# A change to a kernel

A Trainium2 kernel in raw Bass. Each change is traced through the code before it is run; then its result is given, and at the end why.

## The inputs

From the reference program:

~~~python
kernel_name = 'mk_adj_ffn_d1_adj_r2_55b7b3'
_drawn_inputs = setup_inputs
def setup_inputs(seed: int=0):
    np.random.seed(seed)
    _w = jnp.asarray
    def _rec_inputs():
        import jax
        import jax.numpy as jnp
        _gk = jax.random.key(seed)
        x = 7.22e-05 + 1 * jax.random.normal(jax.random.fold_in(_gk, 1), (1354, 512), jnp.float32)
        _a = jax.random.bernoulli(jax.random.fold_in(_gk, 2), 0.0014771, (1354, 1354))
        _a = jnp.logical_or(_a, jnp.swapaxes(_a, -1, -2))
        _a = jnp.logical_or(_a, jnp.eye(1354, dtype=bool))
        adj = _a.astype(jnp.int32)
        return (x, adj)
    x, adj = _rec_inputs()
    def _L0_gnn_setup():
        import jax, jax.numpy as jnp
        import numpy as np
        N = 4096
        F_IN = 512
        F_OUT = 512
        ALPHA = 0.2
        NEG_INF = -9000000000000000.0
        key = jax.random.key(seed)
        k0, k1, k2, k3, k4 = jax.random.split(key, 5)
        input = jax.random.normal(k0, (N, F_IN), dtype=jnp.float32)
        W = jax.random.normal(k1, (F_IN, F_OUT), dtype=jnp.float32) * np.sqrt(2.0 / (F_IN + F_OUT)).astype(np.float32)
        a1 = jax.random.normal(k2, (F_OUT, 1), dtype=jnp.float32) * 0.05
        a2 = jax.random.normal(k3, (F_OUT, 1), dtype=jnp.float32) * 0.05
        adj = jax.random.randint(k4, (N, N), 0, 2, dtype=jnp.int32)
        return {'input': input, 'adj': adj, 'W': W, 'a1': a1, 'a2': a2}
    _L0_gnn_all = _L0_gnn_setup()
    _L0_gnn_in = {k: v for k, v in _L0_gnn_all.items() if k in ('W', 'a1', 'a2')}
    del _L0_gnn_all
    def _L0_ffn_setup():
        import jax, jax.numpy as jnp
        import numpy as np
        key = jax.random.key(seed)
        ks = jax.random.split(key, 5)
        B, T, D, E = (4, 1024, 512, 8)
        inputs = jax.random.normal(ks[0], (B, T, D), dtype=jnp.float32)
        Wr = jax.random.normal(ks[1], (D, E), dtype=jnp.float32) * 0.02
        br = jnp.zeros((E,), dtype=jnp.float32)
        W1 = jax.random.normal(ks[2], (E, D, D), dtype=jnp.float32) * 0.02
        b1 = jnp.zeros((E, D), dtype=jnp.float32)
        W2 = jax.random.normal(ks[3], (E, D, D), dtype=jnp.float32) * 0.02
        b2 = jnp.zeros((E, D), dtype=jnp.float32)
        return {'inputs': inputs, 'Wr': Wr, 'br': br, 'W1': W1, 'b1': b1, 'W2': W2, 'b2': b2}
    _L0_ffn_all = _L0_ffn_setup()
    _L0_ffn_in = {k: v for k, v in _L0_ffn_all.items() if k in ('Wr', 'br', 'W1', 'b1', 'W2', 'b2')}
    del _L0_ffn_all
    return {'x': x, 'adj': adj, 'L0_gnn_W': _L0_gnn_in['W'], 'L0_gnn_a1': _L0_gnn_in['a1'], 'L0_gnn_a2': _L0_gnn_in['a2'], 'L0_ffn_Wr': _L0_ffn_in['Wr'], 'L0_ffn_br': _L0_ffn_in['br'], 'L0_ffn_W1': _L0_ffn_in['W1'], 'L0_ffn_b1': _L0_ffn_in['b1'], 'L0_ffn_W2': _L0_ffn_in['W2'], 'L0_ffn_b2': _L0_ffn_in['b2']}
def setup_inputs(seed=0):
    import zlib
    import numpy as np
    out = dict(_drawn_inputs(seed))
    spreads = {'L0_ffn_br': (0.0, 0.517), 'L0_ffn_b1': (0.0, 0.8), 'L0_ffn_b2': (0.0, 0.41)}
    factors = {'L0_ffn_Wr': 2.811, 'L0_ffn_W1': 8.0, 'L0_ffn_W2': 5.857}
    for name, (base, spread) in spreads.items():
        noise = np.random.default_rng([zlib.crc32(name.encode()), seed]).standard_normal(out[name].shape)
        drawn = base * np.exp(spread * noise) if base else spread * noise
        out[name] = jnp.asarray(drawn.astype(out[name].dtype))
    for name, factor in factors.items():
        out[name] = (out[name] * factor).astype(out[name].dtype)
    return out
~~~

## The kernel

This version passes the check below. Parts that the changes do not touch are left out, as marked.

~~~python
from contextlib import ExitStack
import concourse.bass as bass
from concourse import mybir
ALU = mybir.AluOpType
ACT = mybir.ActivationFunctionType
AX = mybir.AxisListType
F32 = mybir.dt.float32
F32R = mybir.dt.float32r
BF16 = mybir.dt.bfloat16
I32 = mybir.dt.int32
U32 = mybir.dt.uint32
P = 128
MASKED = -9e15
SLOPE = 0.2
EPS = 1e-5
LEAST = -3.0e38
def gat_moe(nc, x, adj, W, a1, a2, Wr, br, W1, b1, W2, b2, out):
    N, D = x.shape
    E = Wr.shape[1]
    KC = D // P
    NT = (N + P - 1) // P
# ... lines 22 to 27 left out
    FCOL = 6
    H0 = D // 2
    WC = D + 2
    BANKS3 = (0, 4, 8, NT)
    assert D == 512 and E == 8 and P < CAP <= 2 * P and CAP == 2 * HALF and NT == 11 and TAIL < P
    x1_d = nc.dram_tensor("x1_rows", [N, ROW], F32).ap()
    def rows(t):
        return TAIL if isinstance(t, int) and t == NT - 1 else P
    def there(t, n=NT):
        return not isinstance(t, int) or 0 <= t < n
    with ExitStack() as ctx:
        def sb(name, shape, dt=F32):
            return ctx.enter_context(nc.sbuf_tensor(name, shape, dt))
        def sem(name):
            return ctx.enter_context(nc.semaphore(name))
# ... lines 43 to 49 stand in the diff
        xt_hi = sb("xt_hi", [P, 2, KC, P], F32R)
        xt_lo = sb("xt_lo", [P, 2, KC, P], F32R)
# ... lines 52 to 57 left out
        w12 = sb("w12", [P, 4, KC, D])
        w1_s, w2_s = w12[:, 0:2, :, :], w12[:, 2:4, :, :]
        xn = w12[:, :, :, :].rearrange("p i c n -> p (i c) n")[:, 0:NT, :]
        ident = sb("ident", [P, P])
        upto = sb("upto", [P, P], BF16)
# ... lines 63 to 69 stand in the diff
        half = sb("half", [P, 1])
        rev_e = sb("rev_e", [P, E])
# ... lines 72 to 74 left out
        mv = sb("mv", [P, NT, 2])
        ve = sb("ve", [P, NT])
        rstd = sb("rstd", [P, NT])
        shift = sb("shift", [P, NT])
        stat2 = sb("stat2", [P, 6])
        ve2 = sb("ve2", [P, 1])
        f12 = sb("f12", [P, NT, 2])
# ... lines 82 to 89 left out
        lmax = sb("lmax", [P, NT])
# ... lines 91 to 95 left out
        gate = sb("gate", [P, NT])
        onehot = sb("onehot", [P, NT, E], BF16)
# ... lines 98 to 105 stand in the diff
        arg = [adj_s[:, i, :].bitcast(F32) for i in range(3)]
# ... lines 107 to 113 stand in the diff
                for i in range(2)]
        gate_s = sb("gate_s", [P, 2, E])
# ... lines 116 to 119 left out
        banks = [ctx.enter_context(nc.psum_tensor(f"bank{i}", [P, 512], F32)) for i in range(8)]
        xt_ps = (banks[0], banks[1])
        h_ps = ((banks[2], banks[3]), (banks[4], banks[5]))
        row_ps, b_ps = (banks[6], banks[7], banks[1]), banks[0]
# ... lines 124 to 127 left out
        gx_ps, hid_ps, eo_ps, y_ps = ((banks[0], banks[1]), (banks[2], banks[3]),
                                      (banks[4], banks[5]), (banks[6], banks[7]))
        s_x = [sem(f"s_xin{t}") for t in range(NT)]
        s_w = [sem(f"s_w{c}") for c in range(KC)]
        s_a = [sem("s_a1"), sem("s_a2")]
        s_small, s_bias = sem("s_small"), sem("s_bias")
        s_adj = [sem(f"s_adj{i}") for i in range(3)]
        s_w1 = [sem("s_w1_0"), sem("s_w1_1")]
        s_w2 = [sem("s_w2_0"), sem("s_w2_1")]
        s_const, s_fill, s_held = sem("s_const"), sem("s_fill"), sem("s_held")
        s_stat, s_mv, s_ve, s_rstd, s_xn = (sem(n) for n in ("s_stat", "s_mv", "s_ve", "s_rstd", "s_xn"))
# ... lines 139 to 146 stand in the diff
        s_low, s_arg, s_prob, s_rinv = (sem(n) for n in ("s_low", "s_arg", "s_prob", "s_rinv"))
        s_pt = [sem(f"s_pt{b}") for b in range(3)]
        s_phi = [sem(f"s_phi{b}") for b in range(3)]
        s_plo = [sem(f"s_plo{b}") for b in range(3)]
        s_o, s_relu, s_x1 = sem("s_o"), sem("s_relu"), sem("s_x1")
        s_out = [sem("s_out0"), sem("s_out1")]
        s_stat2, s_mv2, s_ve2, s_rstd2, s_xn2 = (
            sem(n) for n in ("s_stat2", "s_mv2", "s_ve2", "s_rstd2", "s_xn2"))
        s_x2t, s_x2, s_logit = sem("s_x2t"), sem("s_x2"), sem("s_logit")
        s_lg, s_lmax, s_below, s_first, s_firstm, s_onehot = (
            sem(n) for n in ("s_lg", "s_lmax", "s_below", "s_first", "s_firstm", "s_onehot"))
        s_expl, s_zsum, s_gate, s_what = (sem(n) for n in ("s_expl", "s_zsum", "s_gate", "s_what"))
        s_post, s_posm, s_pos, s_slot, s_slots = (
            sem(n) for n in ("s_post", "s_posm", "s_pos", "s_slot", "s_slots"))
        s_src, s_gates, s_emp, s_dest, s_scale, s_xg = (
            sem(n) for n in ("s_src", "s_gates", "s_emp", "s_dest", "s_scale", "s_xg"))
        s_gt, s_gxt, s_hidv, s_eol, s_eov = (sem(n) for n in ("s_gt", "s_gxt", "s_hidv", "s_eol", "s_eov"))
        s_hid, s_eo, s_y, s_fin = (sem(n) for n in ("s_hid", "s_eo", "s_y", "s_fin"))
        s_x1g = [sem(f"s_x1g{e}") for e in range(E)]
        s_end = [sem("s_end0"), sem("s_end1")]
        def landed(t, par, each=16):
            return (t - par) * (each // 2) + each
        def after(eng, sem_, t, lag):
            if not isinstance(t, int) or t >= lag:
                eng.wait_ge(sem_, t - (lag - 1))
# ... lines 172 to 190 left out
        def _(sp):
            def load_x(t):
                R = rows(t)
                sp.dma_start(x_all[0:R, t, 0:D], x[t * P:t * P + R, :]).then_inc(s_x[t], 16)
            load_x(0)
# ... lines 196 to 201 stand in the diff
            sp.dma_start(br_b[:, :], br.partition_broadcast(P)).then_inc(s_small, 16)
            def load_adj(t):
                R = rows(t)
                if t >= 3:
                    sp.wait_ge(s_prob, t - 2)
                sp.dma_start(adj_s[0:R, t % 3, :], adj[t * P:t * P + R, :]).then_inc(s_adj[t % 3], 16)
            def store_out(t):
                R = rows(t)
                sp.wait_ge(s_x1, t + 1)
                sp.dma_start(out[t * P:t * P + R, :], x_all[0:R, t, 0:D]).then_inc(s_out[t % 2], 16)
            def store_x1(t):
                R = rows(t)
                sp.wait_ge(s_rstd2, t + 1)
                sp.dma_start(x1_d[t * P:t * P + R, :], x_all[0:R, t, :]).then_inc(s_out[t % 2], 16)
            def load_w1(e, par):
                v1 = W1[e, :, :] if isinstance(e, int) else W1[bass.ds(e, 1), :, :].rearrange("a k n -> (a k) n")
                after_halves(sp, s_hid, e, 2)
                sp.dma_start(w1_s[:, par, :, :], v1.rearrange("(c p) n -> p c n", p=P)).then_inc(s_w1[par], 16)
            def load_w2(e, par):
                v2 = W2[e, :, :] if isinstance(e, int) else W2[bass.ds(e, 1), :, :].rearrange("a k n -> (a k) n")
                after_halves(sp, s_eo, e, 2)
                sp.dma_start(w2_s[:, par, :, :], v2.rearrange("(c p) n -> p c n", p=P)).then_inc(s_w2[par], 16)
# ... lines 224 to 228 left out
            for t in range(-2, NT + 1):
# ... lines 230 to 235 left out
                if t == 1:
                    sp.wait_ge(s_xt, NT)
                    sp.wait_ge(s_dot, NT - FCOL)
                if 1 <= t <= 4:
                    (load_w1, load_w2)[(t - 1) % 2]((t - 1) // 2, (t - 1) // 2)
            sweep(sp, load_expert, 0, 0, E, start=2)
            sp.wait_ge(s_end[0], 32 * (E // 2))
            sp.wait_ge(s_end[1], 32 * (E // 2))
        @block.gpsimd
        def _(pool):
# ... lines 246 to 257 stand in the diff
            pool.iota(token1[:, :], pattern=[[P, NT]], base=1, channel_multiplier=1,
                      allow_small_or_imprecise_dtypes=True).then_inc(s_const, 1)
            pool.iota(place1[:, :], pattern=[[1, CAP]], base=1, channel_multiplier=0,
                      allow_small_or_imprecise_dtypes=True).then_inc(s_const, 1)
# ... lines 262 to 282 stand in the diff
                pool.wait_ge(s_relu, t + 1)
                pool.tensor_tensor(x_all[0:R, t, 0:D], x_all[0:R, t, 0:D], relu_s[0:R, :], ALU.add).then_inc(s_x1, 1)
            def power2(t):
                R = rows(t)
                pool.wait_ge(s_ve2, t + 1)
                pool.tensor_tensor(x_all[0:R, t, D + 1:D + 2], ve2[0:R, :], half[0:R, :], ALU.pow).then_inc(s_rstd2, 1)
            pool.wait_ge(s_const, 8)
# ... lines 290 to 316 left out
            for e in range(E - 2, E):
                scatter_out(e)
# ... lines 319 to 337 stand in the diff
                for j in range(2):
                    ins = act.activation(h_hi[0:R, t, j * H0:(j + 1) * H0], h_ps[par][j][0:R, 0:H0], ACT.Copy)
                ins.then_inc(s_hhi, 1)
            def f2_sum(t):
                R = rows(t)
                n = t - FCOL
                act.wait_ge(s_dot, n + 1)
# ... lines 345 to 365 stand in the diff
                for b in range(3):
# ... lines 367 to 410 stand in the diff
                act.wait_ge(s_rinv, t + 1)
                after(act, s_x1, t, 1)
                act.activation(relu_s[0:R, :], o_ps[par][0:R, :], ACT.Relu, scale=rinv[0:R, par, :]
                               ).then_inc(s_relu, 1)
            def p_high(t, par, b):
                R = rows(t)
                act.wait_ge(s_pt[b], t + 1)
                after(act, s_o, t, 2)
                k0, k1 = BANKS3[b], BANKS3[b + 1]
                v = (pt_ps if t else pt0_ps)[b][:, 0:(k1 - k0) * P].rearrange("p (k n) -> p k n", n=P)
                if b < 2:
                    act.activation(pt_hi[:, par, k0:k1, 0:R], v[:, :, 0:R], ACT.Copy).then_inc(s_phi[b], 1)
                else:
                    act.activation(pt_hi[:, par, k0:k1 - 1, 0:R], v[:, 0:k1 - k0 - 1, 0:R], ACT.Copy)
                    act.activation(pt_hi[0:TAIL, par, k1 - 1, 0:R], v[0:TAIL, k1 - k0 - 1, 0:R], ACT.Copy
                                   ).then_inc(s_phi[b], 1)
            def low_slope(t):
                R = rows(t)
                act.wait_ge(s_off, 2 * (t + 1))
                after(act, s_arg, t, 1)
                act.activation(score2[0:R, :], arg[t % 3][0:R, :], ACT.Identity, scale=SLOPE,
                               bias=off_b[0:R, t % 2, :]).then_inc(s_low, 1)
            def exps(t):
                R, par = rows(t), t % 2
                act.wait_ge(s_arg, t + 1)
                after(act, s_pt[2], t, 2)
                after(act, s_rinv, t, 2)
                act.activation(prob[0:R, par, :], arg[t % 3][0:R, :], ACT.Exp,
                               accum_out=rsum[0:R, par, :]).then_inc(s_prob, 1)
            def x2_copy(t, par):
# ... lines 441 to 443 left out
                act.activation(x2t[:, par, :, 0:R], v[:, :, 0:R], ACT.Copy).then_inc(s_x2, 1)
            def exp_below(b):
                t0, t1 = BATCH[b]
# ... lines 447 to 463 stand in the diff
            low_slope(2)
            p_high(1, 1, 0)
            p_high(1, 1, 1)
            exps(2)
            p_high(1, 1, 2)
            low_slope(3)
            for t in range(1, NT - 1):
# ... lines 471 to 475 left out
                if t + 2 < NT:
                    exps(t + 2)
# ... lines 478 to 503 left out
            def eo_bias_low(e, par):
                act.wait_ge(s_eo, e * 2 + 1)
                after_halves(act, s_y, e, 2)
                for c in range(KC // 2):
                    ins = act.activation(eo_t[par][:, c, :], eo_ps[0][:, c * CAP:(c + 1) * CAP],
                                         ACT.Identity, bias=b_cols[:, 1, bass.ds(e * KC + c, 1)])
# ... lines 510 to 516 left out
                if there(e, E):
                    eo_bias_low(e, par)
# ... lines 519 to 536 stand in the diff
            def h_low(t):
                R, par = rows(t), t % 2
                dve.wait_ge(s_hhi, t + 1)
                for j in range(2):
# ... lines 541 to 583 stand in the diff
            stats(7)
            stats(8)
            x_low(5)
            h_low(3)
            stats(9)
            stats(10)
            x_low(6)
            h_low(4)
            x_low(7)
            h_low(5)
            def penalty(t):
                R = rows(t)
                adj_in(dve, t)
                dve.tensor_scalar(arg[t % 3][0:R, :], adj_s[0:R, t % 3, :], 0.0, MASKED,
                                  ALU.is_le, ALU.mult).then_inc(s_pen, 1)
# ... lines 599 to 603 left out
            def offsets(t):
# ... lines 605 to 607 left out
                dve.tensor_tensor(zmax[0:R, i, :], fmax[0:R, i, :], f1t, ALU.add).then_inc(s_zmax, 1)
# ... lines 609 to 613 left out
                dve.tensor_tensor(off_a[0:R, i, :], f1t, rmax[0:R, i, :], ALU.subtract).then_inc(s_off, 1)
                dve.scalar_tensor_tensor(off_b[0:R, i, :], f1t, SLOPE, rmax[0:R, i, :], ALU.mult,
                                         ALU.subtract).then_inc(s_off, 1)
            def argument(t):
                R = rows(t)
                dve.wait_ge(s_low, t + 1)
                dve.scalar_tensor_tensor(arg[t % 3][0:R, :], arg[t % 3][0:R, :], off_a[0:R, t % 2, :],
                                         score2[0:R, :], ALU.add, ALU.max).then_inc(s_arg, 1)
# ... lines 622 to 626 left out
            def p_low(t, par, b):
# ... lines 628 to 631 left out
                if b < 2:
                    dve.tensor_tensor(pt_lo[:, par, k0:k1, 0:R], v[:, :, 0:R],
                                      pt_hi[:, par, k0:k1, 0:R].bitcast(F32), ALU.subtract).then_inc(s_plo[b], 1)
# ... lines 635 to 640 left out
            def residual(t):
                R = rows(t)
                dve.wait_ge(s_relu, t + 1)
                dve.tensor_tensor(x_all[0:R, t, 0:D], x_all[0:R, t, 0:D], relu_s[0:R, :], ALU.add).then_inc(s_x1, 1)
            def stats2(t, par):
                R = rows(t)
                dve.wait_ge(s_x1, t + 1)
                dve.bn_stats(stat2[0:R, :], x_all[0:R, t, 0:D]).then_inc(s_stat2, 1)
            def variance2(t, par):
                R = rows(t)
                hold(dve, s_stat2, t + 1)
                dve.bn_aggr(x_all[0:R, t, D:D + 2], stat2[0:R, :]).then_inc(s_mv2, 1)
                dve.wait_ge(s_mv2, t + 1)
                dve.tensor_scalar(ve2[0:R, :], x_all[0:R, t, D + 1:D + 2], EPS, None, ALU.add).then_inc(s_ve2, 1)
            def normal2(t, par):
# ... lines 656 to 658 left out
                dve.tensor_scalar(xn2[0:R, par, :], x_all[0:R, t, 0:D], x_all[0:R, t, D:D + 1],
                                  x_all[0:R, t, D + 1:D + 2], ALU.subtract, ALU.mult).then_inc(s_xn2, 1)
            def biased(t):
                R = rows(t)
                dve.wait_ge(s_logit, t + 1)
                dve.tensor_tensor(logit[0:R, t, :], logit_ps[0:R, 0:E], br_b[0:R, :], ALU.add).then_inc(s_lg, 1)
            def choose(b):
# ... lines 666 to 669 left out
                dve.tensor_reduce(lmax[:, t0:t1], logit[:, t0:t1, :], AX.X, ALU.max).then_inc(s_lmax, 1)
                dve.wait_ge(s_lmax, b + 1)
                dve.tensor_tensor(below[:, t0:t1, :], logit[:, t0:t1, :],
                                  lmax[:, t0:t1].unsqueeze(2).broadcast_to(by_e), ALU.subtract).then_inc(s_below, 1)
# ... lines 674 to 683 left out
            def token_and_gate(b):
# ... lines 685 to 687 left out
                dve.tensor_reduce(zsum[:, t0:t1], expl[:, t0:t1, :], AX.X, ALU.add).then_inc(s_zsum, 1)
# ... lines 689 to 694 left out
                dve.tensor_tensor(what[:, t0:t1, :, 1], onehot[:, t0:t1, :],
                                  gate[:, t0:t1].unsqueeze(2).broadcast_to(by_e), ALU.mult).then_inc(s_what, 1)
            def places(b):
# ... lines 698 to 700 left out
                dve.tensor_tensor(posm[:, t0:t1, :], pos_ps[b][:, 0:n * E].rearrange("p (t e) -> p t e", t=n),
                                  onehot[:, t0:t1, :], ALU.mult).then_inc(s_posm, 1)
                dve.wait_ge(s_posm, b + 1)
                dve.tensor_reduce(pos[:, t0:t1], posm[:, t0:t1, :], AX.X, ALU.add).then_inc(s_pos, 1)
                dve.wait_ge(s_pt[2], NT)
                dve.wait_ge(s_pos, b + 1)
                dve.tensor_tensor(slot_is[:, t0:t1, :], place1[:, :].unsqueeze(1).broadcast_to([P, n, CAP]),
                                  pos[:, t0:t1].unsqueeze(2).broadcast_to([P, n, CAP]), ALU.is_equal
                                  ).then_inc(s_slot, 1)
            def sources():
                token = [slots_ps[j][0:HALF, 0:2 * E].rearrange("p (e k) -> p e k", k=2)[:, :, 0] for j in range(2)]
                gates = [slots_ps[j][0:HALF, 0:2 * E].rearrange("p (e k) -> p e k", k=2)[:, :, 1] for j in range(2)]
                for j in range(2):
                    dve.wait_ge(s_slots, j + 1)
                    dve.tensor_scalar(src[0:HALF, j, :], token[j], 1.0, -1.0, ALU.max, ALU.add).then_inc(s_src, 1)
                for j in range(2):
                    dve.tensor_copy(gate_s[0:HALF, j, :], gates[j]).then_inc(s_gates, 1)
                    dve.tensor_scalar(emp[0:HALF, j, :], token[j], 1.0, float(NOWHERE), ALU.is_lt,
                                      ALU.mult).then_inc(s_emp, 1)
                for j in range(2):
                    dve.wait_ge(s_emp, j + 1)
# ... lines 722 to 727 stand in the diff
            scores(0)
# ... lines 729 to 735 stand in the diff
            scores(1)
            offsets(1)
            p_low(0, 0, 0)
# ... lines 739 to 746 stand in the diff
            offsets(2)
            p_low(1, 1, 0)
            p_low(1, 1, 1)
            argument(2)
            sum_inverse(1, 1)
            penalty(3)
            scores(3)
            offsets(3)
            dve.wait_ge(s_const, 8)
# ... lines 756 to 793 left out
            def prepare(e):
# ... lines 795 to 801 left out
                dve.tensor_tensor(scale_s[0:HALF, par, :], x1_g[e][0:HALF, :, D + 1], gate_s[0:HALF, :, e],
                                  ALU.mult).then_inc(s_scale, 1)
                dve.wait_ge(s_scale, e + 1)
                for j in range(2):
                    dve.tensor_scalar(xg[0:HALF, par, j, :], x1_g[e][0:HALF, j, 0:D], x1_g[e][0:HALF, j, D:D + 1],
                                      scale_s[0:HALF, par, j:j + 1], ALU.subtract, ALU.mult).then_inc(s_xg, 1)
# ... lines 808 to 815 left out
            def final(e):
                for j in range(2):
                    dve.wait_ge(s_y, e * 2 + j + 1)
                    dve.wait_ge(s_xg, e * 2 + j + 1)
                    v = x1_g[e][0:HALF, j, 0:D]
                    dve.scalar_tensor_tensor(v, y_ps[j][0:HALF, :], gate_s[0:HALF, j, e:e + 1], v,
                                             ALU.mult, ALU.add).then_inc(s_fin, 1)
# ... lines 823 to 829 left out
                if e < E:
                    eo_bias_high(e)
# ... lines 832 to 880 stand in the diff
                        o = (t - BANKS3[b]) * P
                        ins = pe.matmul(row_ps[b][:, o:o + R], f12[0:R, t, 1:2].broadcast_to([R, P]),
                                        ident[0:R, 0:R], start=True, stop=True)
                    ins.then_inc(s_row, 1)
            def p_turn(t, par, b):
                R = rows(t)
# ... lines 887 to 893 stand in the diff
                else:
                    pe.wait_ge(s_plo[b], t)
                for k in range(BANKS3[b], BANKS3[b + 1]):
                    K = rows(k)
                    o = (k - BANKS3[b]) * P
# ... lines 899 to 901 left out
            def attend(t, par, b):
                R = rows(t)
                pe.wait_ge(s_plo[b], t + 1)
# ... lines 905 to 911 stand in the diff
                        ins = pe.matmul(o_ps[par][0:R, :], p[0:K, par, k, 0:R], h[0:K, k, :],
                                        start=(k == 0 and n == 0), stop=(k == NT - 1 and n == 2))
                if b == 2:
                    ins.then_inc(s_o, 1)
            def x2_turn(t, par):
                R = rows(t)
                pe.wait_ge(s_xn2, t + 1)
                after(pe, s_x2, t, 1)
                for c in range(KC):
                    ins = pe.transpose(x2_ps[:, c * P:c * P + R], xn2[0:R, par, c * P:(c + 1) * P],
# ... lines 922 to 949 left out
            def dispatch(b):
# ... lines 951 to 956 left out
                for j in range(2):
# ... lines 958 to 961 left out
                                        start=(t == 0), stop=(t == NT - 1))
# ... lines 963 to 989 stand in the diff
            ins.then_inc(s_bt, 1)
# ... lines 991 to 995 left out
            pe.wait_ge(s_const, 8)
# ... lines 997 to 1047 left out
            def out_turn(e, par):
                after_halves(pe, s_fin, e, 1)
                for half_, done in ((0, s_eol), (1, s_eov)):
                    pe.wait_ge(done, e + 1)
                    for j in range(2):
                        for c in range(half_ * KC // 2, (half_ + 1) * KC // 2):
                            ins = pe.transpose(y_ps[j][0:HALF, c * P:(c + 1) * P],
# ... lines 1055 to 1058 left out
            def expert(e, par):
# ... lines 1060 to 1062 left out
                    in_turn(e + 1, 1 - par)
                if there(e - 1, E):
# ... lines 1065 to 1074 stand in the diff
            spin(4)
            sweep(pe, expert, 1, 1, E, start=0)
# ... lines 1077 to 1094 left out
~~~

## The check

Each version is built for the chip and then run in the instruction-level simulator with its race detector on. The run must end, and the outputs must be finite and agree with the reference within bounds. A version can fail by a data race, a semaphore race, a deadlock, NaN or inf, wrong values, a read of memory that it has not written, or a refusal by the build. The simulator fills memory that was never written with NaN and refuses most reads of bytes that still belong to an earlier tile.

## Change 1, to the kernel above

~~~diff
--- before.py
+++ after.py
@@ -43,7 +43,7 @@
         x_all = sb("x_all", [P, NT, ROW])
         h_hi = sb("h_hi", [P, NT, D], F32R)
         h_lo = sb("h_lo", [P, NT, D], F32R)
-        w_raw = sb("w_raw", [P, KC, D])
+        w_raw = sb("w_raw", [P, KC, WC])
         w_hi = sb("w_hi", [P, KC, WC], F32R)
         w_lo = sb("w_lo", [P, KC, WC], F32R)
         x2t = sb("x2t", [P, 2, KC, P])
@@ -63,7 +63,6 @@
         ones = sb("ones", [P, P], BF16)
         vecs = sb("vecs", [P, 4, D])
         a_b, wa2_b = (vecs[:, 0, :], vecs[:, 1, :]), vecs[:, 2, :]
-        wa = sb("wa", [P, 2, KC])
         wr_s = sb("wr_s", [P, KC, E])
         br_b = sb("br_b", [P, E])
         b_cols = sb("b_cols", [P, 2, E * KC])
@@ -98,8 +97,8 @@
         what = sb("what", [P, NT, E, 2])
         posm = sb("posm", [P, NT, E])
         pos = sb("pos", [P, NT])
-        relu_s = w_raw[:, 0, :]
-        xn2 = w_raw[:, 2:4, :]
+        relu_s = w_raw[:, 0, 0:D]
+        xn2 = w_raw[:, 2:4, 0:D]
         b_rows = w_raw[0:E * KC, 1, 0:2 * P].rearrange("q (j p) -> q j p", j=2)
         dot = prob[:, 1, 0:2 * D].rearrange("p (i n) -> p i n", i=2)
         junks = [v[:, i * D:(i + 1) * D] for v in (prob[:, 0, :], prob[:, 1, :], score2, f2b) for i in range(2)]
@@ -107,7 +106,7 @@
         slot_is = prob[:, :, :].rearrange("p i n -> p (i n)")[:, 0:NT * CAP].rearrange("p (t n) -> p t n", t=NT)
         x1_g = [v[:, :, :].rearrange("p t n -> p (t n)")[:, i * 2 * ROW:(i + 1) * 2 * ROW].rearrange(
             "p (j n) -> p j n", j=2) for v, n in ((wide, 2), (vecs, 1), (x_all, E - 3)) for i in range(n)]
-        xg = w_raw[:, :, :].rearrange("p (i j) n -> p i j n", i=2)
+        xg = w_raw[:, :, 0:D].rearrange("p (i j) n -> p i j n", i=2)
         gx_t = [prob[:, i, 0:KC * CAP].rearrange("p (c n) -> p c n", c=KC) for i in range(2)]
         hid = [adj_s[:, i, 0:KC * CAP].bitcast(F32).rearrange("p (c n) -> p c n", c=KC) for i in range(2)]
         eo_t = [adj_s[:, i, KC * CAP:2 * KC * CAP].bitcast(F32).rearrange("p (c n) -> p c n", c=KC)
@@ -139,8 +138,9 @@
         s_shift, s_dot = sem("s_shift"), sem("s_dot")
         s_f2, s_xt, s_xhi, s_xlo = (sem(n) for n in ("s_f2", "s_xt", "s_xhi", "s_xlo"))
         s_h, s_hhi, s_hlo = (sem(n) for n in ("s_h", "s_hhi", "s_hlo"))
-        s_wa, s_whi, s_wa1, s_wlo, s_wa2t, s_wa2b = (
-            sem(n) for n in ("s_wa", "s_whi", "s_wa1", "s_wlo", "s_wa2t", "s_wa2b"))
+        s_xn0 = sem("s_xn0")
+        s_wa, s_whi, s_wlo, s_wa2t, s_wa2b = (
+            sem(n) for n in ("s_wa", "s_whi", "s_wlo", "s_wa2t", "s_wa2b"))
         s_row, s_f2b, s_bt, s_bc = (sem(n) for n in ("s_row", "s_f2b", "s_bt", "s_bc"))
         s_pen, s_fmax, s_zmax, s_rmax, s_off = (
             sem(n) for n in ("s_pen", "s_fmax", "s_zmax", "s_rmax", "s_off"))
@@ -196,6 +196,7 @@
             load_x(1)
             for a, i in ((a1, 0), (a2, 1)):
                 sp.dma_start(a_b[i], a.rearrange("n o -> (n o)").partition_broadcast(P)).then_inc(s_a[i], 16)
+            sp.wait_ge(s_w[0], 16)
             for t in range(2, NT):
                 load_x(t)
             sp.dma_start(wr_s[:, :, :], Wr.rearrange("(c p) e -> p c e", p=P)).then_inc(s_small, 16)
@@ -246,12 +247,12 @@
             pool.memset(ident[:, :], 0.0).then_inc(s_fill, 1)
             pool.memset(upto[:, :], 1.0).then_inc(s_fill, 1)
             pool.memset(half[:, :], -0.5).then_inc(s_const, 1)
+            pool.memset(ones[:, :], 1.0).then_inc(s_const, 1)
             pool.wait_ge(s_fill, 2)
             pool.affine_select(out=ident[:, :], in_=ident[:, :], compare_op=ALU.not_equal, fill=1.0,
                                base=0, pattern=[[-1, P]], channel_multiplier=1).then_inc(s_const, 1)
             pool.affine_select(out=upto[:, :], in_=upto[:, :], compare_op=ALU.is_ge, fill=0.0,
                                base=0, pattern=[[1, P]], channel_multiplier=-1).then_inc(s_const, 1)
-            pool.memset(ones[:, :], 1.0).then_inc(s_const, 1)
             pool.memset(logit[:, :, :], 0.0).then_inc(s_const, 1)
             pool.iota(rev_e[:, :], pattern=[[-1, E]], base=E, channel_multiplier=0,
                       allow_small_or_imprecise_dtypes=True).then_inc(s_const, 1)
@@ -262,21 +263,28 @@
             pool.wait_ge(s_const, 1)
             def power(t):
                 R = rows(t)
+                pool.wait_ge(s_mv, t + 1)
+                pool.tensor_scalar(ve[0:R, t:t + 1], mv[0:R, t, 1:2], EPS, None, ALU.add).then_inc(s_ve, 1)
                 pool.wait_ge(s_ve, t + 1)
                 pool.tensor_tensor(rstd[0:R, t:t + 1], ve[0:R, t:t + 1], half[0:R, :], ALU.pow).then_inc(s_rstd, 1)
-                pool.wait_ge(s_rstd, t + 1)
-                pool.tensor_scalar(shift[0:R, t:t + 1], mv[0:R, t, 0:1], -1.0, rstd[0:R, t:t + 1], ALU.mult,
-                                   ALU.mult).then_inc(s_shift, 1)
+                if t > 0:
+                    pool.wait_ge(s_rstd, t + 1)
+                    pool.tensor_scalar(shift[0:R, t:t + 1], mv[0:R, t, 0:1], -1.0, rstd[0:R, t:t + 1], ALU.mult,
+                                       ALU.mult).then_inc(s_shift, 1)
             def f2_product(t):
                 R = rows(t)
                 n = t - FCOL
-                pool.wait_ge(s_xn, t + 1)
+                pool.wait_ge(s_xn, t)
                 pool.wait_ge(s_wa2b, 1)
                 after(pool, s_f2, n, 2)
                 pool.tensor_tensor(dot[0:R, n % 2, :], xn[0:R, t, :], wa2_b[0:R, :], ALU.mult).then_inc(s_dot, 1)
-            for t in range(NT):
+            for t in range(NT - 2):
                 power(t)
-            for t in range(FCOL, NT):
+            f2_product(FCOL)
+            f2_product(FCOL + 1)
+            for t in range(NT - 2, NT):
+                power(t)
+            for t in range(FCOL + 2, NT):
                 f2_product(t)
             def residual(t):
                 R = rows(t)
@@ -319,19 +327,25 @@
         @block.scalar
         def _(act):
             for c in range(KC):
-                act.dma_start(w_raw[:, c, :], W[c * P:(c + 1) * P, :]).then_inc(s_w[c], 16)
+                act.dma_start(w_raw[:, c, 0:D], W[c * P:(c + 1) * P, :]).then_inc(s_w[c], 16)
+            act.wait_ge(s_const, 1)
+            act.activation(lmax[:, 0:1], half[:, :], ACT.Identity)
             def normal(t):
                 R = rows(t)
                 act.wait_ge(s_x[t], 16)
-                act.wait_ge(s_shift, t + 1)
+                act.wait_ge(s_shift, t)
                 act.activation(xn[0:R, t, :], x_all[0:R, t, 0:D], ACT.Identity, scale=rstd[0:R, t:t + 1],
                                bias=shift[0:R, t:t + 1]).then_inc(s_xn, 1)
             def x_high(t):
                 R, par = rows(t), t % 2
                 act.wait_ge(s_xt, t + 1)
-                after(act, s_h, t, 2)
                 src_ = xt_ps[par][:, :].rearrange("p (c n) -> p c n", c=KC)
-                act.activation(xt_hi[:, par, :, 0:R], src_[:, :, 0:R], ACT.Copy).then_inc(s_xhi, 1)
+                if t < 2:
+                    act.activation(x2t[:, par, :, 0:R], src_[:, :, 0:R], ACT.Copy).then_inc(s_xhi, 1)
+                else:
+                    if t >= 4:
+                        act.wait_ge(s_h, t - 1)
+                    act.activation(xt_hi[:, par, :, 0:R], src_[:, :, 0:R], ACT.Copy).then_inc(s_xhi, 1)
             def h_high(t):
                 R, par = rows(t), t % 2
                 act.wait_ge(s_h, t + 1)
@@ -345,21 +359,18 @@
                 act.activation(dot[0:R, n % 2, :], dot[0:R, n % 2, :], ACT.Copy,
                                accum_out=f12[0:R, t, 1:2]).then_inc(s_f2, 1)
             def w_high(j):
+                c0, c1 = ((0, H0), (H0, WC))[j]
                 for c in range(KC):
                     act.wait_ge(s_w[c], 16)
-                    if j == 1:
-                        ins = act.activation(w_hi[:, c, H0 + 2:WC], w_raw[:, c, H0:D], ACT.Copy)
-                    else:
-                        ins = act.activation(w_hi[:, c, 0:H0], w_raw[:, c, 0:H0], ACT.Copy)
-                ins.then_inc(s_whi, 1)
-            def wa_high():
-                act.wait_ge(s_wa, 2 * KC)
-                act.activation(w_hi[:, :, H0:H0 + 2], wa[:, :, :].rearrange("p i c -> p c i"), ACT.Copy).then_inc(s_wa1, 1)
+                if j == 1:
+                    act.wait_ge(s_wa, 2 * KC)
+                act.activation(w_hi[:, :, c0:c1], w_raw[:, :, c0:c1], ACT.Copy).then_inc(s_whi, 1)
             def wa2_copy():
                 act.wait_ge(s_wa2t, 1)
                 act.activation(wa2_b[:, :], row_ps[0][:, :], ACT.Copy).then_inc(s_wa2b, 1)
             def bias_rows():
-                act.wait_ge(s_wlo, 3)
+                act.wait_ge(s_wlo, 2)
+                act.wait_ge(s_h, 2)
                 act.dma_start(b_rows[:, 0, :], b1.rearrange("e (c p) -> (e c) p", p=P)).then_inc(s_bias, 16)
                 act.dma_start(b_rows[:, 1, :], b2.rearrange("e (c p) -> (e c) p", p=P)).then_inc(s_bias, 16)
             def f2_rows():
@@ -367,44 +378,44 @@
                     lo, hi = BANKS3[b] * P, min(BANKS3[b + 1] * P, N)
                     act.wait_ge(s_row, b + 1)
                     act.activation(f2b[:, lo:hi], row_ps[b][:, 0:hi - lo], ACT.Copy).then_inc(s_f2b, 1)
-            normal(0)
+            x_high(0)
             normal(1)
-            w_high(1)
-            x_high(0)
             w_high(0)
             x_high(1)
+            w_high(1)
             normal(2)
-            wa_high()
             normal(3)
             x_high(2)
             h_high(0)
+            x_high(3)
+            h_high(1)
             wa2_copy()
             bias_rows()
             normal(4)
-            x_high(3)
-            h_high(1)
+            x_high(4)
+            h_high(2)
             normal(5)
             normal(6)
-            x_high(4)
-            h_high(2)
+            x_high(5)
+            h_high(3)
             normal(7)
             normal(8)
-            x_high(5)
-            h_high(3)
+            x_high(6)
+            h_high(4)
             f2_sum(6)
             normal(9)
+            f2_sum(7)
             normal(10)
-            x_high(6)
-            h_high(4)
-            f2_sum(7)
-            f2_sum(8)
             x_high(7)
             h_high(5)
+            f2_sum(8)
             f2_sum(9)
+            x_high(8)
+            h_high(6)
             f2_sum(10)
             f2_rows()
-            x_high(8)
-            h_high(6)
+            x_high(9)
+            h_high(7)
             def relu_out(t, par):
                 R = rows(t)
                 act.wait_ge(s_o, t + 1)
@@ -447,17 +458,15 @@
                 act.wait_ge(s_below, b + 1)
                 act.activation(expl[:, t0:t1, :], below[:, t0:t1, :], ACT.Exp).then_inc(s_expl, 1)
             low_slope(0)
-            x_high(9)
-            h_high(7)
-            exps(0)
             x_high(10)
             h_high(8)
-            low_slope(1)
+            exps(0)
             for b in range(3):
                 p_high(0, 0, b)
+            low_slope(1)
             h_high(9)
+            exps(1)
             h_high(10)
-            exps(1)
             act.wait_ge(s_bt, 1)
             act.activation(b_cols[:, :, :], b_ps[:, 0:2 * E * KC].rearrange("p (j n) -> p j n", j=2),
                            ACT.Copy).then_inc(s_bc, 1)
@@ -519,18 +528,27 @@
             sweep(act, expert, 0, 1, E)
         @block.vector
         def _(dve):
-            def stats(t):
+            def spread(t):
                 R = rows(t)
                 dve.wait_ge(s_x[t], 16)
                 dve.bn_stats(stat[0:R, t, :], x_all[0:R, t, 0:D]).then_inc(s_stat, 1)
+            def moments(t):
+                R = rows(t)
                 dve.wait_ge(s_stat, t + 1)
                 dve.bn_aggr(mv[0:R, t, :], stat[0:R, t, :]).then_inc(s_mv, 1)
-                dve.wait_ge(s_mv, t + 1)
-                dve.tensor_scalar(ve[0:R, t:t + 1], mv[0:R, t, 1:2], EPS, None, ALU.add).then_inc(s_ve, 1)
+            def stats(t):
+                spread(t)
+                moments(t)
+            def normal_first():
+                dve.wait_ge(s_mv, 1)
+                dve.wait_ge(s_rstd, 1)
+                dve.tensor_scalar(xn[:, 0, :], x_all[:, 0, 0:D], mv[:, 0, 0:1], rstd[:, 0:1], ALU.subtract,
+                                  ALU.mult).then_inc(s_xn0, 1)
             def x_low(t):
                 R, par = rows(t), t % 2
                 dve.wait_ge(s_xhi, t + 1)
-                after(dve, s_h, t, 2)
+                if t >= 4:
+                    dve.wait_ge(s_h, t - 1)
                 v = xt_ps[par][:, :].rearrange("p (c n) -> p c n", c=KC)
                 dve.tensor_tensor(xt_lo[:, par, :, 0:R], v[:, :, 0:R], xt_hi[:, par, :, 0:R].bitcast(F32),
                                   ALU.subtract).then_inc(s_xlo, 1)
@@ -541,43 +559,35 @@
                     dve.tensor_tensor(h_lo[0:R, t, j * H0:(j + 1) * H0], h_ps[par][j][0:R, 0:H0],
                                       h_hi[0:R, t, j * H0:(j + 1) * H0].bitcast(F32), ALU.subtract)
                 k = 2 if t < FCOL else 1
-                dve.tensor_copy(f12[0:R, t, 0:k], h_ps[par][0][0:R, H0:H0 + k]).then_inc(s_hlo, 1)
+                dve.tensor_copy(f12[0:R, t, 0:k], h_ps[par][1][0:R, H0:H0 + k]).then_inc(s_hlo, 1)
             def dots(i):
                 dve.wait_ge(s_a[i], 16)
                 for c in range(KC):
                     dve.wait_ge(s_w[c], 16)
-                    dve.tensor_tensor_reduce(junks[i * KC + c], w_raw[:, c, :], a_b[i], 1.0, 0.0, ALU.mult,
-                                             ALU.add, wa[:, i, c:c + 1]).then_inc(s_wa, 1)
+                    dve.tensor_tensor_reduce(junks[i * KC + c], w_raw[:, c, 0:D], a_b[i], 1.0, 0.0, ALU.mult,
+                                             ALU.add, w_raw[:, c, D + i:D + i + 1]).then_inc(s_wa, 1)
             def w_low(j):
-                dve.wait_ge(s_whi, 2 - j)
-                if j == 1:
-                    ins = dve.tensor_tensor(w_lo[:, :, H0 + 2:WC], w_raw[:, :, H0:D],
-                                            w_hi[:, :, H0 + 2:WC].bitcast(F32), ALU.subtract)
-                else:
-                    ins = dve.tensor_tensor(w_lo[:, :, 0:H0], w_raw[:, :, 0:H0], w_hi[:, :, 0:H0].bitcast(F32),
-                                            ALU.subtract)
-                ins.then_inc(s_wlo, 1)
-            def wa_low():
-                dve.wait_ge(s_wa1, 1)
-                dve.tensor_tensor(w_lo[:, :, H0:H0 + 2], wa[:, :, :].rearrange("p i c -> p c i"),
-                                  w_hi[:, :, H0:H0 + 2].bitcast(F32), ALU.subtract).then_inc(s_wlo, 1)
-            stats(0)
-            stats(1)
+                c0, c1 = ((0, H0), (H0, WC))[j]
+                dve.wait_ge(s_whi, j + 1)
+                dve.tensor_tensor(w_lo[:, :, c0:c1], w_raw[:, :, c0:c1], w_hi[:, :, c0:c1].bitcast(F32),
+                                  ALU.subtract).then_inc(s_wlo, 1)
+            spread(0)
+            moments(0)
+            spread(1)
+            moments(1)
+            normal_first()
             dots(0)
-            x_low(0)
+            dots(1)
+            stats(2)
+            stats(3)
+            w_low(0)
             w_low(1)
-            x_low(1)
-            stats(2)
-            dots(1)
-            w_low(0)
-            wa_low()
-            stats(3)
             x_low(2)
+            stats(4)
             h_low(0)
-            stats(4)
             x_low(3)
+            stats(5)
             h_low(1)
-            stats(5)
             stats(6)
             x_low(4)
             h_low(2)
@@ -722,6 +732,7 @@
                     dve.scalar_tensor_tensor(dest[0:HALF, j, :], token[j], -1.0, emp[0:HALF, j, :], ALU.add,
                                              ALU.max).then_inc(s_dest, 1)
             penalty(0)
+            penalty(1)
             x_low(8)
             h_low(6)
             dve.wait_ge(s_f2b, 3)
@@ -729,7 +740,6 @@
             offsets(0)
             x_low(9)
             h_low(7)
-            penalty(1)
             argument(0)
             x_low(10)
             h_low(8)
@@ -739,8 +749,8 @@
             p_low(0, 0, 1)
             p_low(0, 0, 2)
             h_low(9)
+            argument(1)
             h_low(10)
-            argument(1)
             sum_inverse(0, 0)
             penalty(2)
             scores(2)
@@ -832,49 +842,71 @@
         @block.tensor
         def _(pe):
             pe.wait_ge(s_const, 2)
+            def spin(n):
+                for _ in range(n):
+                    pe.matmul(y_ps[1][:, :], ones[:, :], ones[:, :].unsqueeze(1).broadcast_to([P, 4, P]),
+                              start=True, stop=True)
+            spin(10)
+            pe.wait_ge(s_const, 3)
             def x_turn(t):
                 R, par = rows(t), t % 2
-                pe.wait_ge(s_xn, t + 1)
-                after(pe, s_xlo, t, 2)
+                if t == 0:
+                    pe.wait_ge(s_xn0, 1)
+                else:
+                    pe.wait_ge(s_xn, t)
+                if t >= 4:
+                    pe.wait_ge(s_xlo, t - 3)
+                elif t >= 2:
+                    pe.wait_ge(s_xhi, t - 1)
                 if t == NT - 2:
                     pe.wait_ge(s_f2b, 3)
                 for c in range(KC):
                     ins = pe.transpose(xt_ps[par][:, c * P:c * P + R], xn[0:R, t, c * P:(c + 1) * P],
                                        ident[0:R, 0:R])
                 ins.then_inc(s_xt, 1)
+            def h_raw(t, j):
+                c0, c1 = ((0, H0), (H0, WC))[j]
+                pe.wait_ge(s_xhi, t + 1)
+                if j == 1:
+                    pe.wait_ge(s_wa, 2 * KC)
+                for c in range(KC):
+                    if t == 0:
+                        pe.wait_ge(s_w[c], 16)
+                    ins = pe.matmul(h_ps[t][j][:, 0:c1 - c0], x2t[:, t, c, :], w_raw[:, c, c0:c1],
+                                    start=(c == 0), stop=(c == KC - 1))
+                if j == 1:
+                    ins.then_inc(s_h, 1)
             def h_half(t, j):
                 R, par = rows(t), t % 2
-                c0, c1 = ((0, H0 + 2), (H0 + 2, WC))[j]
+                c0, c1 = ((0, H0), (H0, WC))[j]
                 after(pe, s_hlo, t, 2)
                 for n, (a, w) in enumerate(((xt_hi, w_hi), (xt_lo, w_hi), (xt_hi, w_lo))):
                     if n == 0:
                         pe.wait_ge(s_xhi, t + 1)
-                        pe.wait_ge(s_whi, 2 - j)
-                        if j == 0:
-                            pe.wait_ge(s_wa1, 1)
+                        pe.wait_ge(s_whi, j + 1)
                     elif n == 1:
-                        pe.wait_ge(s_xlo, t + 1)
+                        pe.wait_ge(s_xlo, t - 1)
                     else:
-                        pe.wait_ge(s_wlo, 1 if j == 1 else 3)
+                        pe.wait_ge(s_wlo, j + 1)
                     for c in range(KC):
                         ins = pe.matmul(h_ps[par][j][0:R, 0:c1 - c0], a[:, par, c, 0:R], w[:, c, c0:c1],
                                         start=(n == 0 and c == 0), stop=(n == 2 and c == KC - 1))
-                if j == 0:
+                if j == 1:
                     ins.then_inc(s_h, 1)
             def h_product(t):
+                h_half(t, 0)
                 h_half(t, 1)
-                h_half(t, 0)
             def wa2_turn():
                 pe.wait_ge(s_wa, 2 * KC)
                 for c in range(KC):
-                    ins = pe.matmul(row_ps[0][:, c * P:(c + 1) * P], wa[:, 1, c:c + 1].broadcast_to([P, P]),
+                    ins = pe.matmul(row_ps[0][:, c * P:(c + 1) * P], w_raw[:, c, D + 1:D + 2].broadcast_to([P, P]),
                                     ident[:, :], start=True, stop=True)
                 ins.then_inc(s_wa2t, 1)
             def f2_turn():
                 pe.wait_ge(s_hlo, FCOL)
                 pe.wait_ge(s_f2, NT - FCOL)
                 pe.wait_ge(s_wa2b, 1)
-                pe.wait_ge(s_xlo, 8)
+                pe.wait_ge(s_xlo, 6)
                 for b in range(3):
                     for t in range(BANKS3[b], BANKS3[b + 1]):
                         R = rows(t)
@@ -887,7 +919,7 @@
                 pe.wait_ge(s_prob, t + 1)
                 if t == 0:
                     pe.wait_ge(s_f2b, 3)
-                    pe.wait_ge(s_xlo, NT - 1)
+                    pe.wait_ge(s_xlo, NT - 3)
                 elif t == 1:
                     pe.wait_ge(s_plo[2], 1)
                     pe.wait_ge(s_hlo, NT)
@@ -905,7 +937,7 @@
                 if b == 0:
                     after(pe, s_relu, t, 2)
                 if t == 0:
-                    pe.wait_ge(s_hlo, NT - 1 if b < 2 else NT)
+                    pe.wait_ge(s_hlo, BANKS3[b + 1])
                 for k in range(BANKS3[b], BANKS3[b + 1]):
                     K = rows(k)
                     for n, (p, h) in enumerate(((pt_lo, h_hi), (pt_hi, h_lo), (pt_hi, h_hi))):
@@ -963,27 +995,29 @@
                     if t1 == NT:
                         ins.then_inc(s_slots, 1)
             x_turn(0)
+            h_raw(0, 0)
             x_turn(1)
-            h_half(0, 1)
-            h_half(1, 1)
+            h_raw(1, 0)
+            h_raw(0, 1)
             x_turn(2)
-            h_half(0, 0)
-            h_half(1, 0)
+            h_raw(1, 1)
             wa2_turn()
             x_turn(3)
             for t in range(2, NT - 4):
                 h_product(t)
                 x_turn(t + 2)
+            h_half(NT - 4, 0)
             f2_turn()
-            for t in range(NT - 4, NT - 1):
-                h_product(t)
-                if t + 2 < NT:
-                    x_turn(t + 2)
+            h_half(NT - 4, 1)
+            x_turn(NT - 2)
+            h_product(NT - 3)
+            x_turn(NT - 1)
+            h_product(NT - 2)
             for b in range(3):
                 p_turn(0, 0, b)
             h_product(NT - 1)
             pe.wait_ge(s_bias, 32)
-            pe.wait_ge(s_xlo, NT)
+            pe.wait_ge(s_xlo, NT - 2)
             for j in range(2):
                 ins = pe.transpose(b_ps[:, j * E * KC:(j + 1) * E * KC], b_rows[:, j, :],
                                    ident[0:E * KC, 0:E * KC])
@@ -1065,10 +1099,6 @@
                     out_turn(e - 1, 1 - par)
                 if there(e, E):
                     second_layer(e, par)
-            def spin(n):
-                for _ in range(n):
-                    pe.matmul(y_ps[1][:, :], ones[:, :], ones[:, :].unsqueeze(1).broadcast_to([P, 4, P]),
-                              start=True, stop=True)
             pe.wait_ge(s_lg, NT)
             spin(24)
             in_turn(0, 0)
~~~

### Trace

1. The diff, in order.
- `w_raw` grows from D to WC columns; `wa` goes; `relu_s`, `xn2` and `xg` take columns 0:D.
- `s_xn0` is new; `s_wa1` goes.
- SP waits `s_w[0]` before loading tiles 2 and later.
- Pool issues `ones` right after `half`, computes `ve` in `power`, skips `shift` for tile 0, and interleaves two `f2_product` calls.
- ACT gains a write of `lmax[:, 0:1]`; tiles 0 and 1 go to `x2t`; `w_high` is split at H0; the order changes.
- DVE gains `normal_first`, puts the dots into `w_raw[:, c, D+i]`, renumbers `x_low`, and moves `penalty(1)` and `argument(1)`.
- PE gains `spin(10)` and `h_raw`, renumbers its `s_xlo` and `s_xn` waits, and relaxes `s_hlo` in `attend`.

2. Space and operands. `w_raw` gains 4*2*4 = 32 bytes per partition and `wa` gave back 2*4*4 = 32, so there is no growth. `h_raw` multiplies F32 `x2t` by F32 `w_raw` into 256 or 258 fp32 columns, inside one 2 KiB bank. Pool's new `tensor_scalar` uses only SBUF. The operands are legal as printed.

3. Constants. Pool now counts half 1, ones 2, ident 3, upto 4, logit 5, then the three iotas to 8. PE spins after 2 and reads `ident` only after 3. ACT reads `half` after 1. The total remains 8, which the later waits of 8 need. `spin(10)` writes bank 7, which is also `row_ps[1]`; both writers are PE, and the Trainium skill states that matmuls complete in program order.

4. Does anyone read `lmax[:, 0:1]` before the real value? ACT's early write is followed on its FIFO by all its normal work. DVE's `choose` depends on logits, which descend from that work, and overwrites the cell.

5. First tile. `moments(0)` brings `s_mv` to 1; Pool makes `ve` and `rstd`, with a wait on `s_ve` between them; `normal_first` waits on `s_mv` and `s_rstd` and writes all 128 rows of `xn` tile 0. PE's `x_turn(0)` waits on `s_xn0`. For tile 1 the shift count is 1 and `normal(1)` waits on 1; for tile 10 both are 10. `x_turn(t)` and `f2_product(t)` wait on `s_xn` t, which `normal(t)` supplies. The renumbering is exact.

6. Columns. Weights occupy 0:512 and the dots 512:514. Half 1 is 256:514, so `h_ps[par][1]` columns 256 and 257 hold them, and `h_low` copies from exactly there. `w_high(1)` and `h_raw(t, 1)` wait for all eight dots; `w_low(1)` waits for `w_high(1)`. During `w_high(0)` the dots write other bytes.

7. Is `w_raw` overwritten while PE still reads it? `bias_rows` waits on `s_wlo` 2 and `s_h` 2. The second comes from `h_raw(1, 1)`, the last raw product. `wa2_turn` reads only column 513, beyond `b_rows` (0:256), and beyond `relu_s` and `xn2` as well. That reuse is ordered.

8. Turn buffers. `x_low` starts at tile 2, so `x_low(t)` brings `s_xlo` to t-1. `x_turn(2)` and `x_turn(3)` wait on `s_xhi` 1 and 2; `x_turn(4)` waits on `s_xlo` 1, from tile 2; `x_turn(10)` waits on 7, from tile 8. `x_high(4)` waits on `s_h` 3, from product 2; `x_high(10)` on 9, from product 8. In `f2_turn`, `s_xlo` 6 is tile 7, the last user of bank 1. `p_turn(0)` waits on 8, tile 9, and the bias transpose on 9, tile 10. Each `s_xlo` and `s_h` count here names its old event.

9. Can the new order deadlock early? `x_high(0)` needs `x_turn(0)`, which needs only DVE, Pool and SP's first two `x` loads. `w_high(1)` needs the dots, whose inputs are DMAs. `x_turn(2)` needs `normal(2)`, after `w_high(1)`, with the dots already independent. `x_high(4)` needs `h_product(2)`, which needs `h_low(0)`, which needs `h_high(0)` earlier on ACT. It advances.

10. Middle. Pool does `f2_product(6)` and `(7)` before `power(9)`; they need `normal(6)`, `normal(7)` and `wa2_copy`, all before ACT's `normal(9)`. DVE's `stats(9)` follows `h_low(3)`, whose `h_high(3)` is earlier on ACT. `f2_product(10)` waits on `s_f2` 3, met by `f2_sum(8)`. `f2_turn` needs `f2_sum(10)`, whose predecessors `x_high(8)` and `h_high(6)` need only work PE issues before `f2_turn`.

11. Tail. `x_high(9)` needs `x_turn(9)`, which needs `f2_rows`, ahead of it on ACT. `x_turn(10)` follows product 8, needing `h_low(6)`. `argument(0)` needs `low_slope(0)`, supplied by `offsets(0)`. `low_slope(1)` follows `p_high(0, 0, b)`; it needs `offsets(1)`, ahead of the DVE `p_low` calls. `h_high(9)` then releases `h_low(9)`, DVE runs `argument(1)`, ACT runs `exps(1)` and `h_high(10)`, and `h_low(10)` follows. No cycle appears.

12. `attend(0, 0, b)` now waits on `s_hlo` 4, 8 and 11, instead of 10, 10 and 11. For data, k reaches 3, 7 and 10, so rows are present. Could the old 10 also have guarded a bank? If `o_ps[0]` shared bank 4 or 5, `h_low(9)` and `h_high(9)` might still be reading there. The lines naming `o_ps` and the order of `attend(0)` against `p_turn(1)` are left out. `p_turn(1)` waits on `s_hlo` NT, so it closes the question if it precedes `attend(0)`; the separate `s_plo[2]` wait there, redundant after `attend(0, 0, 2)`, hints at that. Not decided by printed lines.

13. `x2t` is reused by `x2_copy` only after PE's later transpose, behind all of `h_raw` on PE. `xn` tile 0 is overwritten by weight loads only after `s_xt` NT, which follows `x_turn(0)`. Both reuses are ordered.

14. The counts, columns and orders printed all hold. The riskiest new access is the earlier write of `o_ps` in `attend`, for which the printed candidate is `p_turn(1)`'s wait on `s_hlo` NT; a bank race there is the leading residual risk. The forecast is a pass.

Verdict before the run: it passes the check (chance of passing: 69 in 100).

### Result

The version failed with a data race.

~~~text
PsumBankConflict: PSUM bank conflict (core 0): PE WRITE(bank4) and the earlier Activation READ(bank4) both use PSUM bank 4, partitions 0-31, and nothing orders them: the earlier instruction is Activation instruction #65 and engine PE is only synchronized with Activation instructions through #60.
Prior Instruction I-587 : ACT Activation wait:S[s_h]>=10 out=[dt.float32r@h_hi_set+4608:[[5632, 128], [1, 256]]] in=[dt.float32@bank4_set:[[512, 128], [1, 256]], 0, 1, 0] func=ActivationFunctionType.Copy 
Current Instruction I-2202 :  PE Matmult wait:S[s_hlo]>=4 out=[dt.float32@bank4_set:[[512, 128], [1, 512]]] in=[dt.float32r@h_hi_set:[[5632, 128], [1, 512]], dt.float32r@pt_lo_set:[[2816, 128], [1, 128]]] start_tensor_calc=True stop_tensor_calc=False tile_size=(128, 128) tile_position=(0, 0) 
~~~

## Trying a fix

Step 12 raised this fault. PE I-2202 is `attend(0, 0, 0)`, passing on `s_hlo` 4 and writing `o_ps[0]` in bank4; ACT #65, I-587, is `h_high(9)`. The wait must count 10: `h_low(9)` follows `s_hhi` 10. The old line supplies it.

~~~diff
--- before.py
+++ after.py
@@ -938,5 +938,5 @@
                     after(pe, s_relu, t, 2)
                 if t == 0:
-                    pe.wait_ge(s_hlo, BANKS3[b + 1])
+                    pe.wait_ge(s_hlo, NT - 1 if b < 2 else NT)
                 for k in range(BANKS3[b], BANKS3[b + 1]):
                     K = rows(k)
~~~

With count 10 the first `o_ps[0]` write follows `h_low(9)`, which itself waited for `h_high(9)`, so both readers of banks 4 and 5 are done. No cycle shows: `h_high(9)` needs only `low_slope(1)` and `p_high(0, 0, b)` before it, and PE issues product 9 and `p_turn(0)` earlier. The remaining risk is a second fault behind this one, in the reordered start or in a left-out alias. Chance of passing: 87 in 100.

The patched version passed the check.

The pass confirms that waiting for `s_hlo` 10 removes the conflict and that the schedule ends; the patched version was not run on a chip. It cures the fault and gives up the relaxed wait, so the first `attend` product cannot overlap tile 9's reads. "The wait must count 10" holds for the engine orders as printed; another cure, not run, would put `h_high(9)` before `p_high(0, 0, 0)` and `h_low(9)` before `p_low(0, 0, 0)`. "needs only" is too narrow: ACT also runs `x_high(10)`, `h_high(8)` and `exps(0)` before `h_high(9)`.

## Why change 1 failed

The waits and queue orders that admit a PE write have to cover the last readers of the bank and quadrants it writes, as well as the rows that the matmul reads. The rule comes from the Trainium skill's PSUM page, which asks for semaphore guards by bank and quadrant. Before the change, `NT - 1 if b < 2 else NT` did both jobs.

A chip is exposed too: the same page says two engines in one bank and quadrant at once raise an error and return wrong data, and a write before the read loses `h` (not run).

The trace in hindsight. Step 12 reached the right line and asked the right question, then left it open. Step 14 said that the printed counts and orders all hold, which is false for the counts 4 and 8 in `attend`, and forecast a pass. It leaned on `p_turn(1)` with `pe.wait_ge(s_hlo, NT)` coming before `attend(0)`, and called the separate `s_plo[2]` wait a hint of that. The message refutes it: at `attend`'s first matmul PE was not yet ordered behind that read. The line that places `o_ps[0]` in bank 4 is left out; the message shows the placement.

The printed code pointed the other way. For b = 0, `k` runs only to 3, so data needed 4, and the removed value was 10. A surplus of six needed a reason, and ten is exactly the count at which tile 9, the last par 1 user of `banks[4]` and `banks[5]`, is drained. Tile 10 uses banks 2 and 3, which fits the old wait stopping at 10. The order `p_high(0, 0, b)`, `low_slope(1)`, `h_high(9)` was printed and had been walked in step 11.

To carry over. When a wait is lowered to what the data needs, account for the surplus of the old count: check which PSUM bank the waiting matmul overwrites and whether the old value also released that bank's last readers.
